# Edge-weighted graph aggregation followed by a top-2 mixture-of-experts feed-forward layer

A Trainium2 kernel in Tile, and a series of changes to it. Each change is traced through the code, then its result is given.

The first phase turns windows of sorted edges into adjacency columns, and `dense` multiplies these on TensorE with the normalised features and router logits in `xn_sb`; `add` collects the products in `acc`. The second phase picks two experts per node, lists the rows of each expert by tiles of 128, and writes records to `xr_d` and the residual to `y_d`. Experts then run in slots: `load_slot` fetches weights and rows, `head` transposes and scales the rows, `layer_1` and `layer_2` apply the expert, and `put_y` adds the result to `y_d` by an indirect DMA. Three early slots and the slots that are certain to exist run unconditionally, further whole and half slots run under nested `tc.If`, and the final slots write their rows straight to `out`. Within `manual_schedule` the listed engines keep the code's order, while semaphores for data and for tile slots are generated from the accesses.

## The inputs

The reference program's inputs, by name, type and shape:

~~~text
x: float32 [2048, 256]
src: int32 [67584]
dst: int32 [67584]
edge_weight: float32 [67584]
node_vec1: float32 [2048, 1]
L0_ffn_Wr: float32 [256, 8]
L0_ffn_br: float32 [8]
L0_ffn_ln_g: float32 [8, 256]
L0_ffn_ln_b: float32 [8, 256]
L0_ffn_W1: float32 [8, 256, 1024]
L0_ffn_b1: float32 [8, 1024]
L0_ffn_W2: float32 [8, 1024, 256]
L0_ffn_b2: float32 [8, 256]
~~~

## The kernel

This version passes the check below. Parts that the changes do not touch are left out, as marked.

~~~python
from contextlib import ExitStack
from functools import partial
import concourse.bass as bass
import concourse.tile as tile
from concourse import mybir
from concourse._compat import with_exitstack
from concourse.bass import ds
from concourse.masks import make_identity
F32 = mybir.dt.float32
BF16 = mybir.dt.bfloat16
F16 = mybir.dt.float16
I32 = mybir.dt.int32
AF = mybir.ActivationFunctionType
OP = mybir.AluOpType
AX = mybir.AxisListType
PSUM = bass.MemoryType.PSUM
DRAM = bass.MemoryType.DRAM
WAITS = mybir.DependencyInfo(mybir.DependencyClass.Sync, mybir.DependencyReason.DATA)
P = 128
EPS = 1e-5
@with_exitstack
def kernel_body(
# ... lines 23 to 38 left out
):
    nc = tc.nc
    N, D = x.shape
    NE, _, H = W1.shape
    E = src.shape[0]
    NB = N // P
    EJ = E // P
    KD = D // P
    KH = H // P
    GC = 2
    NG = N // GC
    GQ = NG // P
    RK = NB * GC
    GB = P // GC
    GH = GB // 2
    QP = P // RK
    CB = 4
    TS = 256
    TT = TS // P
    SURE = (2 * N // P - NE) // TT
    NF = (2 * N // P + NE - 1) // TT
    NU = NF + NE
    DX = D + NE
    RW = D + 4
    AHEAD = 2
    EARLY = 3
    consts = ctx.enter_context(tc.tile_pool(name="consts", bufs=1))
    small = ctx.enter_context(tc.tile_pool(name="small", bufs=2))
    dram = ctx.enter_context(tc.tile_pool(name="dram", bufs=1, space=DRAM))
    gnn = ctx.enter_context(ExitStack())
    xpool = gnn.enter_context(tc.tile_pool(name="xpool", bufs=1))
    first_i = xpool.tile([P, 1], I32, name="first_i")
    nc.sync.dma_start(first_i, dst.rearrange("(p j) -> p j", p=P)[:, 0:1])
    acc = consts.tile([P, NB, DX], F32, name="acc")
    xv = x.rearrange("(b p) d -> p b d", p=P)
    xn_sb = xpool.tile([P, NB, DX], F32, name="xn_sb")
# ... lines 75 to 77 left out
    nv_rows = small.tile([NB, P], F32, name="nv_rows", bufs=1)
    nc.sync.dma_start(nv_rows, node_vec1.rearrange("(b p) o -> b (p o)", p=P))
    b1_rows = small.tile([NE * KH, P], F32, name="b1_rows", bufs=1)
    nc.sync.dma_start(b1_rows, b1.rearrange("e (c p) -> (e c) p", p=P))
    g_rows = small.tile([NE * KD, P], F32, name="g_rows", bufs=1)
    nc.sync.dma_start(g_rows, ln_g.rearrange("e (k p) -> (e k) p", p=P))
    be_rows = small.tile([NE * KD, P], F32, name="be_rows", bufs=1)
    nc.sync.dma_start(be_rows, ln_b.rearrange("e (k p) -> (e k) p", p=P))
    wr_sb = consts.tile([P, KD, NE], F32, name="wr_sb")
    nc.scalar.dma_start(wr_sb, Wr.rearrange("(k p) e -> p k e", p=P))
    br_sb = consts.tile([P, NE], F32, name="br_sb")
    nc.scalar.dma_start(br_sb, bass.AP(tensor=br.tensor, offset=br.offset, ap=[[0, P], [1, NE]]))
    ident = consts.tile([P, P], F32, name="ident")
    make_identity(nc, ident)
    jp = consts.tile([P, P], I32, name="jp")
    nc.gpsimd.iota(jp, pattern=[[1, P]], base=0, channel_multiplier=-1)
    before = consts.tile([P, P], BF16, name="before")
    nc.vector.tensor_scalar(before, jp, 0.0, None, op0=OP.is_gt)
    ones = consts.tile([P, P], F32, name="ones")
    nc.vector.memset(ones, 1.0)
    ones_b = consts.tile([P, P], BF16, name="ones_b")
    nc.vector.memset(ones_b, 1.0)
    iota_p = consts.tile([P, P], F32, name="iota_p")
    nc.gpsimd.iota(iota_p, pattern=[[1, P]], base=0, channel_multiplier=0,
                   allow_small_or_imprecise_dtypes=True)
    eps_sb = consts.tile([P, 1], F32, name="eps_sb")
    nc.vector.memset(eps_sb, EPS)
    eps2_sb = consts.tile([P, 1], F32, name="eps2_sb")
    nc.vector.memset(eps2_sb, EPS * EPS)
    tok1 = consts.tile([P, NB, 4], F16, name="tok1")
    nc.gpsimd.iota(tok1, pattern=[[P, NB], [0, 4]], base=1, channel_multiplier=1,
                   allow_small_or_imprecise_dtypes=True)
    spare_r = consts.tile([P, TT], F32, name="spare_r")
    nc.gpsimd.iota(spare_r, pattern=[[P, TT]], base=N, channel_multiplier=1,
                   allow_small_or_imprecise_dtypes=True)
    seen = consts.tile([P, NE], F32, name="seen")
    nc.gpsimd.iota(seen, pattern=[[NB, NE]], base=0, channel_multiplier=0,
                   allow_small_or_imprecise_dtypes=True)
    lists = consts.tile([P, P], F32, name="lists")
    slot_e = consts.tile([P, NU], F32, name="slot_e")
    tile_0 = consts.tile([P, TT, NU], F32, name="tile_0")
    slot_i = consts.tile([1, NU + 2], I32, name="slot_i")
    xr_d = dram.tile([N + TS, RW], F32, name="xr_d")
    y_d = dram.tile([N + TS, D], F32, name="y_d")
    cols_d = dram.tile([NE, P, KH + 2 * KD], F32, name="cols_d")
    none = consts.tile([P, RW], F32, name="none")
    nc.vector.memset(none, 0.0)
    nc.vector.memset(none[:, D:D + 2], -1.0)
    iota_b = consts.tile([P, P], BF16, name="iota_b")
    nc.vector.tensor_copy(iota_b, iota_p)
    iota_h = consts.tile([P, P], F16, name="iota_h")
    nc.vector.tensor_copy(iota_h, iota_p)
    col0 = consts.tile([P, GQ], F32, name="col0")
    nc.gpsimd.iota(col0, pattern=[[GC * P, GQ]], base=0, channel_multiplier=GC,
                   allow_small_or_imprecise_dtypes=True)
    col16 = consts.tile([P, GQ], F32, name="col16")
    nc.vector.tensor_scalar(col16, col0, -float(NB), None, op0=OP.mult)
    colm = consts.tile([P, GQ], F32, name="colm")
    nc.vector.tensor_scalar(colm, col0, -1.0, -0.5, op0=OP.mult, op1=OP.add)
    colp = consts.tile([P, GQ], F32, name="colp")
    nc.vector.tensor_scalar(colp, col0, 1.0, -0.5, op0=OP.mult, op1=OP.add)
    c15 = consts.tile([P, 1], F32, name="c15")
    nc.vector.memset(c15, 1.5)
    cols_1 = gnn.enter_context(tc.tile_pool(name="cols_1", bufs=CB))
    ps_s = gnn.enter_context(tc.tile_pool(name="ps_s", bufs=2, space=PSUM))
    edges = gnn.enter_context(ExitStack())
    cols_0 = edges.enter_context(tc.tile_pool(name="cols_0", bufs=CB))
    pool = lambda name, bufs, **k: edges.enter_context(tc.tile_pool(name=name, bufs=bufs, **k))
# ... lines 146 to 149 left out
    used_q = find.tile([P, GQ], F32, name="used_q")
    blk = find.tile([P, GQ], F32, name="blk")
    blk_i = find.tile([P, GQ], I32, name="blk_i")
    mid = find.tile([P, GQ], F32, name="mid")
    at = find.tile([P, GQ], F32, name="at")
    at_i = find.tile([P, GQ], I32, name="at_i")
    def find_blocks(pf, q0, q1):
        less = find.tile([P, GQ, P], F32, name="less")
        l = less[:, q0:q1, :]
        nc.vector.tensor_tensor(l, pf[:, None, :].to_broadcast([P, q1 - q0, P]),
                                col0[:, q0:q1, None].to_broadcast([P, q1 - q0, P]), OP.is_lt)
        nc.vector.tensor_reduce(blk[:, q0:q1], l, AX.X, OP.add)
        nc.vector.tensor_scalar(blk[:, q0:q1], blk[:, q0:q1], -1.0, 0.0, op0=OP.add, op1=OP.max)
        nc.vector.tensor_copy(blk_i[:, q0:q1], blk[:, q0:q1])
        nc.vector.tensor_scalar(mid[:, q0:q1], blk[:, q0:q1], float(EJ), EJ / 2, op0=OP.mult,
                                op1=OP.add)
    def get_run(q):
        runs[q] = find.tile([P, EJ], I32, name="run", bufs=3)
        nc.gpsimd.indirect_dma_start(
            out=runs[q],
            out_offset=None,
            in_=dst.rearrange("(p j) -> p j", p=P),
            in_offset=bass.IndirectOffsetOnAxis(ap=blk_i[:, q:q + 1], axis=0),
        )
    def count_before(q):
        sign = find.tile([P, EJ], BF16, name="sign")
        nc.scalar.activation(sign, runs[q], AF.Sign, bias=colp[:, q:q + 1], scale=-1.0,
                             accum_out=at[:, q:q + 1])
    def get_win(q):
# ... lines 179 to 182 left out
        for name, t, dt in (("s", src, I32), ("d", dst, I32), ("w", edge_weight, F32)):
            w = find.tile([P, P], dt, name=f"win_{name}", bufs=3)
# ... lines 185 to 191 left out
    def block_stats(bn, mv, t, blocks):
        for b in blocks:
            nc.vector.bn_stats(bn[:, b, :], t[:, b, :D])
            nc.vector.bn_aggr(mv[:, b, :], bn[:, b, :])
# ... lines 196 to 206 left out
    def keys_of(q):
        s_i, d_i, _ = wins[q]
        cl = prep.tile([P, P], F32, name="cl")
        nc.scalar.activation(cl, d_i, AF.Identity, bias=col16[:, q:q + 1], scale=float(NB))
        b_i = prep.tile([P, P], I32, name="b_i")
        nc.vector.tensor_scalar(b_i, s_i, 7, None, op0=OP.arith_shift_right)
        f = prep.tile([P, 2, P], F32, name="f")
        nc.vector.scalar_tensor_tensor(f[:, 0, :], b_i, -float(P), s_i, op0=OP.mult, op1=OP.add)
        nc.vector.tensor_tensor(f[:, 1, :], cl, b_i, OP.add)
        return f
    def turn_keys(q, f):
        pk = ps_k.tile([P, 3, P], F32, name="pk")
# ... lines 219 to 221 left out
        w2 = keys.tile([P, P, 3, 2], BF16, name="w2")
        nc.scalar.copy(w2[:, :, 0, :], pk[:, 2, :, None].to_broadcast([P, P, 2]))
        k2 = keys.tile([P, 2, P, 2], BF16, name="k2")
# ... lines 225 to 227 left out
        own = prep.tile([P, P], F32, name="own")
# ... lines 229 to 231 left out
    def next_part(q, i):
        k2, w2, rest = parts[q]
        r = prep.tile([P, P], F32, name=f"r{i}")
        nc.vector.tensor_tensor(r, rest, w2[:, :, i - 1, 0], OP.subtract)
        nc.scalar.copy(w2[:, :, i, :], r[:, :, None].to_broadcast([P, P, 2]))
        parts[q] = (k2, w2, r)
    def make_hots(n):
        k2, w2, _ = parts[n // 4]
        g = n % 4
        hl = hotl.tile([P, GH, P], BF16, name="hl")
        nc.vector.tensor_tensor(hl.rearrange("p g (n t) -> p g n t", t=2),
                                two(k2[:, 0], g, P), pair(P), OP.is_equal)
        eq = hotr.tile([P, GH, RK], BF16, name="eq")
        nc.vector.tensor_tensor(eq.rearrange("p g (n t) -> p g n t", t=2),
                                two(k2[:, 1], g, RK), pair(RK), OP.is_equal)
        hr = hotr.tile([P, GH, 3, RK], BF16, name="hr")
# ... lines 248 to 253 left out
    def make_cols(n, hl, hr):
        cb, h = n // 2, n % 2
        if h == 0:
            ads[cb] = dram.tile([P, NB, P], F32, name="ad", bufs=CB)
        ad_v = ads[cb].rearrange("(m j) b r -> (j b) m r", m=GB // QP)
        ar = rowsp.tile([P, GH // QP, P], F32, name="ar")
        for m0 in range(0, GH // QP, 4):
            pa = ps_a.tile([P, 4, P], F32, name="pa")
# ... lines 262 to 270 left out
        if h == 1:
            acs[cb] = (cols_0, cols_1)[cb // CB % 2].tile([P, NB, P], F32, name="ac")
            nc.sync.dma_start(acs[cb], ads[cb])
    def dense(g, b):
        pa = ps_s.tile([P, 2, 512], F32, name="py1")
        for i in range(2):
            for c in range(CB):
                nc.tensor.matmul(pa[:, i, :DX], acs[g * CB + c][:, b + i, :],
                                 xn_sb[:, g * CB + c, :], start=(c == 0), stop=(c == CB - 1))
        return b, pa
    def add(b, pa):
        nc.vector.tensor_add(acc[:, b:b + 2, :], acc[:, b:b + 2, :], pa[:, :, :DX])
    ads, acs = {}, {}
    ET = mybir.EngineType
    ALL = {ET.DVE, ET.Pool, ET.PE, ET.Activation, ET.SP}
    with tc.manual_schedule(engines=ALL):
        first = find.tile([P, 1], F32, name="first")
        nc.vector.tensor_copy(first, first_i)
        diag = find.tile([P, P], F32, name="diag")
        nc.vector.tensor_scalar(diag, ident, first, None, op0=OP.mult)
        pf = ps_s.tile([P, 2, 512], F32, name="py1")[:, 0, :P]
# ... lines 292 to 296 left out
        bn = small.tile([P, NB, 6], F32, name="bn", bufs=1)
        mv = small.tile([P, NB, 2], F32, name="mv", bufs=1)
# ... lines 299 to 314 left out
        NH = 2 * NB
        for n in range(NH):
# ... lines 317 to 337 left out
            if g >= 0 and k < 2 * CB - 1:
                for b in range(2 * k, 2 * k + (4 if k == 2 * CB - 2 else 2), 2):
                    late.append(dense(g, b))
            if f is not None:
                turn_keys(q + 2, f)
            if n == 0:
                block_stats(bn, mv, acc, range(10, NB))
                sd = small.tile([P, NB], F32, name="sd", bufs=1)
                nc.scalar.activation(sd, mv[:, :, 1], AF.Sqrt, bias=eps_sb, scale=1.0)
                rs = small.tile([P, NB], F32, name="rs", bufs=1)
                nc.vector.reciprocal(rs, sd)
                shift = small.tile([P, NB], F32, name="shift", bufs=1)
                nc.vector.scalar_tensor_tensor(shift, mv[:, :, 0], -1.0, rs, op0=OP.mult,
                                               op1=OP.mult)
            if n == 1:
                tr = ps_k.tile([P, 3, P], F32, name="pk").rearrange("p a b -> p (a b)")
                nt = NE * KH + 2 * NE * KD + NB
                cols = consts.tile([P, nt], F32, name="cols")
                o = 0
                for rows in (b1_rows, g_rows, be_rows, nv_rows):
                    m = rows.shape[0]
                    nc.tensor.transpose(tr[:, o:o + m], rows, ident[:m, :m])
                    o += m
                for k in range(KD):
# ... lines 362 to 365 left out
                by_e = consts.tile([P, NE, KH + 2 * KD], F32, name="by_e")
# ... lines 367 to 372 left out
                wc = consts.tile([P, KD, NE], F32, name="wc")
# ... lines 374 to 376 left out
            if 2 <= n < 6:
                for b in range(4 * (n - 2), 4 * (n - 1)):
                    nc.scalar.activation(xn_sb[:, b, :D], acc[:, b, :D], AF.Identity,
                                         bias=shift[:, b:b + 1], scale=rs[:, b:b + 1])
            if 4 <= n < 8:
                b0 = 4 * (n - 4)
                pl = ps_s.tile([P, 2, 512], F32, name="py1")
                for b in range(4):
                    for k in range(KD):
                        nc.tensor.matmul(pl[:, 0, b * NE:(b + 1) * NE], xT[:, 2 * b + k, :],
                                         wc[:, k, :], start=(k == 0), stop=(k == KD - 1))
                nc.scalar.copy(xn_sb[:, b0:b0 + 4, D:],
                               pl[:, 0, :4 * NE].rearrange("p (b e) -> p b e", e=NE))
            if 3 <= n < 7:
                b0 = 4 * (n - 3)
                pt = ps_s.tile([P, 2, 512], F32, name="py1").rearrange("p a (b r) -> p (a b) r",
                                                                       r=P)
                for b in range(4):
                    for k in range(KD):
                        nc.tensor.transpose(pt[:, 2 * b + k, :],
                                            xn_sb[:, b0 + b, k * P:(k + 1) * P], ident)
                xT = rowsp.tile([P, GH // QP, P], F32, name="ar")
                nc.scalar.copy(xT, pt)
# ... lines 400 to 403 left out
            if n == 8:
                less_m = small.tile([P, NB], F32, name="less_m", bufs=1)
# ... lines 406 to 409 left out
                nc.sync.dma_start(xr_d[N:, :].rearrange("(t p) c -> p t c", p=P),
                                  none[:, None, :].to_broadcast([P, TT, RW]))
                nc.sync.dma_start(y_d[N:, :].rearrange("(t p) d -> p t d", p=P),
                                  none[:, None, :D].to_broadcast([P, TT, D]))
            if n == NH - 3:
                used = small.tile([P, 1], F32, name="used", bufs=1)
                nc.vector.tensor_reduce(used, used_q, AX.X, OP.add)
                used_i = small.tile([1, 1], I32, name="used_i", bufs=1)
                pu = ps_k.tile([P, 3, P], F32, name="pk")[:, 0, :1]
# ... lines 419 to 428 left out
    xn_d = dram.tile([N, DX], F32, name="xn_d")
    last_g = NB // CB - 1
    with tc.If(n_used < E):
# ... lines 432 to 441 left out
        with tc.tile_pool(name="any", bufs=2) as anyp, tc.tile_pool(
            name="ps_any", bufs=2, space=PSUM
        ) as ps_any:
            off = anyp.tile([P, NB], F32, name="off", bufs=1)
            nc.gpsimd.iota(off, pattern=[[-P, NB]], base=0, channel_multiplier=0,
                           allow_small_or_imprecise_dtypes=True)
            with tc.For_i(0, E // P, 1) as t:
                cells = []
                for name, a, dt in (("s_t", src, I32), ("d_t", dst, I32),
                                    ("w_t", edge_weight, F32)):
                    cell = anyp.tile([P, 1], dt, name=name)
# ... lines 453 to 455 left out
                g = anyp.tile([P, DX], F32, name="g")
# ... lines 457 to 462 left out
                s_f = anyp.tile([P, 1], F32, name="s_f")
                nc.vector.tensor_copy(s_f, s_t)
                s_b = anyp.tile([P, NB], F32, name="s_b")
                nc.vector.tensor_scalar(s_b, off, s_f, None, op0=OP.add)
                for b in range(NB):
                    hot = anyp.tile([P, P], F32, name="hot")
                    nc.vector.tensor_scalar(hot, iota_p, s_b[:, b:b + 1], w_t, op0=OP.is_equal,
                                            op1=OP.mult)
                    ps = ps_any.tile([P, DX], F32, name="ps")
                    nc.tensor.matmul(ps, hot, g, start=True, stop=True)
                    nc.vector.tensor_add(acc[:, b, :], acc[:, b, :], ps)
    right = lambda name, bufs, **k: ctx.enter_context(
        tc.tile_pool(name=name, bufs=bufs, side="right", reuse_waits="tile", **k))
    NA = 10
    wpool = right("wpool", 1)
    slotp = right("slot", 2)
    ps_x = ctx.enter_context(tc.tile_pool(name="ps_x", bufs=1, side="right", space=PSUM))
    ps_r = ctx.enter_context(tc.tile_pool(name="ps_r", bufs=1, side="right", space=PSUM))
    route_s = ctx.enter_context(ExitStack())
    route = route_s.enter_context(
        tc.tile_pool(name="route", bufs=2, side="right", reuse_waits="tile"))
    def new_set(pool, i, n=TT):
        return (
            pool.tile([P, n, RW], F32, name=f"xs{i}"),
            pool.tile([P, KD, H], F32, name=f"w1_{i}"),
            pool.tile([P, KH, D], F32, name=f"w2_{i}"),
            pool.tile([P, KH + 2 * KD], F32, name=f"ec{i}"),
            pool.tile([P, D], F32, name=f"b2_{i}"),
        )
    def new_head(pool, i, n=TT):
        return (
            pool.tile([P, KD, n * P], F32, name=f"xeT{i}"),
            pool.tile([P, n], F32, name=f"wt{i}"),
            pool.tile([P, n, D], F32, name=f"b2w{i}"),
        )
    class Slot:
        def __init__(self, i, n, set_, to, head_, early=False):
            self.i, self.n, self.set, self.to, self.head, self.early = i, n, set_, to, head_, early
    sets = [new_set(wpool, i) for i in range(AHEAD + 1)]
    tos = [wpool.tile([P, TT], I32, name=f"to_i{i}") for i in range(AHEAD + 7)]
    heads = [new_head(wpool, i) for i in range(2)]
    LAST = SURE - EARLY - 2
    whole = []
    for i in range(EARLY + NF):
        k = i - EARLY if i - EARLY < LAST else i - EARLY + 2
        if k < NF:
            whole.append(Slot(k if i >= EARLY else i, TT, i % len(sets), i % (AHEAD + 2), i % 2,
                              i < EARLY))
    finals = [Slot(LAST + i, TT, 3 + i, AHEAD + 2 + i, 2 + i) for i in range(2)]
    halves = [Slot(NF + i, 1, 5 + i if i < 2 else (i - 2) % 3, AHEAD + 4 + i % 3, 4 + i % 2)
              for i in range(NE)]
    with tc.manual_schedule(engines=ALL - {ET.Pool}):
        listed = ps_r.tile([P, 2, P], F32, name="listed")
        counts = ps_r.tile([P, 4, 16, NE], F32, name="counts")
        lists_0 = route.tile([P, P], F32, name="lists_0", bufs=1)
        squares = route.tile([P, NB], F32, name="squares", bufs=1)
        def square(b):
            sq = route.tile([P, D], F32, name="sq")
            nc.scalar.activation(sq, acc[:, b, :D], AF.Square, bias=less_m[:, b:b + 1], scale=1.0,
                                 accum_out=squares[:, b:b + 1])
        def batch(i, b, n):
            return {"i": i, "b": b, "n": n, "full": [P, n, NE]}
        def wide(s, t):
            return t[:, :, None].to_broadcast(s["full"])
        def roots(s):
            s["sd"] = sd2 = route.tile([P, 2, s["n"]], F32, name=f"sd2{s['i']}", bufs=1)
            sq = squares[:, s["b"]:s["b"] + s["n"]]
            nc.scalar.activation(sd2[:, 0, :], sq, AF.Sqrt, bias=eps_sb, scale=1.0 / D)
            nc.scalar.activation(sd2[:, 1, :], sq, AF.Sqrt, bias=eps2_sb, scale=(1.0 + EPS) / D)
        def scales(s):
            b0 = s["b"]
            s["r"] = r = route.tile([P, 2, s["n"]], F32, name=f"r{s['i']}", bufs=1)
            nc.vector.reciprocal(r, s["sd"])
            ms = route.tile([P, s["n"]], F32, name=f"ms{s['i']}", bufs=1)
            nc.vector.tensor_mul(ms, less_m[:, b0:b0 + s["n"]], r[:, 1, :])
            s["rec"] = rec = route.tile([P, s["n"], RW], F32, name=f"rec{s['i']}", bufs=1)
            for j in range(s["n"]):
                nc.scalar.activation(rec[:, j, :D], acc[:, b0 + j, :D], AF.Identity,
                                     bias=ms[:, j:j + 1], scale=r[:, 1, j:j + 1])
            nc.sync.dma_start(y_d[:N, :].rearrange("(b p) d -> p b d", p=P)[:, b0:b0 + s["n"], :],
                              acc[:, b0:b0 + s["n"], :D])
        def logits(s):
            s["z"] = z = route.tile(s["full"], F32, name=f"z{s['i']}", bufs=1)
            nc.vector.tensor_mul(z, acc[:, s["b"]:s["b"] + s["n"], D:], wide(s, s["r"][:, 0, :]))
            nc.vector.tensor_add(z, z, br_sb[:, None, :].to_broadcast(s["full"]))
            s["top"] = route.tile([P, 2, s["n"]], F32, name=f"top{s['i']}", bufs=1)
            s["hit"] = route.tile([P, s["n"], 2, NE], F32, name=f"hit{s['i']}", bufs=1)
        def best(s, i):
# ... lines 551 to 553 left out
            other = route.tile(s["full"], F32, name=f"other{s['i']}", bufs=1)
# ... lines 555 to 562 left out
        def count(s):
            hit = s["hit"]
            s["sel"] = sel = route.tile(s["full"], BF16, name=f"sel{s['i']}", bufs=1)
            nc.vector.tensor_add(sel, hit[:, :, 0, :], hit[:, :, 1, :])
            seen_b = route.tile([P, NE], BF16, name=f"seen_b{s['i']}", bufs=1)
            nc.vector.tensor_copy(seen_b, seen)
            s["seen"] = seen_b
            more = route.tile([P, NE], F32, name=f"more{s['i']}", bufs=1)
            nc.vector.tensor_reduce(more, sel.rearrange("p b e -> p e b"), AX.X, OP.add)
            nc.vector.tensor_add(seen, seen, more)
            s["seen_t"] = seen_t = route.tile([P, NE], BF16, name=f"seen_t{s['i']}", bufs=1)
            nc.vector.tensor_copy(seen_t, seen)
        def sum_counts(s):
            sel, seen_b = s["sel"], s["seen"]
            s["pc"] = pc = counts[:, s["i"], :s["n"], :]
            nc.tensor.matmul(pc, before, sel, start=True, stop=False)
            nc.tensor.matmul(pc, ones_b, seen_b[:, None, :].to_broadcast(s["full"]), start=False,
                             stop=False)
            for d in range(1, s["n"]):
                nc.tensor.matmul(pc[:, d:, :], ones_b, sel[:, :s["n"] - d, :], start=False,
                                 stop=(d == s["n"] - 1))
            s["all"] = counts[:, 2 + s["i"], 0, :]
            nc.tensor.matmul(s["all"], ones_b, s["seen_t"], start=True, stop=True)
        def shares(s):
            top = s["top"]
            s["odds"] = e = route.tile([P, s["n"]], F32, name=f"e{s['i']}", bufs=1)
            nc.vector.tensor_sub(e, top[:, 1, :], top[:, 0, :])
            nc.scalar.activation(e, e, AF.Exp)
        def set_shares(s):
            e, rec = s["odds"], s["rec"]
            both = route.tile([P, s["n"]], F32, name=f"both{s['i']}", bufs=1)
            nc.vector.tensor_scalar(both, e, 1.0, None, op0=OP.add)
            nc.vector.reciprocal(rec[:, :, D + 2], both)
            nc.vector.tensor_mul(rec[:, :, D + 3], e, rec[:, :, D + 2])
            nc.sync.dma_start(
                xr_d[:N, :].rearrange("(b p) c -> p b c", p=P)[:, s["b"]:s["b"] + s["n"], :], rec)
        def places(s):
            at_e = route.tile([P, s["n"], 2, NE], F32, name=f"at_e{s['i']}", bufs=1)
            nc.vector.tensor_tensor(at_e, s["hit"],
                                    s["pc"][:, :, None, :].to_broadcast([P, s["n"], 2, NE]), OP.mult)
            place = route.tile([P, s["n"] * 2], F32, name=f"place{s['i']}", bufs=1)
            nc.vector.tensor_reduce(place, at_e.rearrange("p b i e -> p (b i) e"), AX.X, OP.add)
            place_i = route.tile([P, s["n"] * 2], I32, name=f"place_i{s['i']}", bufs=1)
            nc.vector.tensor_copy(place_i, place)
            spots_i = route.tile([P, 2, s["n"] * 2], I32, name=f"spots_i{s['i']}", bufs=1)
            nc.vector.tensor_scalar(spots_i[:, 0], place_i, P - 1, None, op0=OP.bitwise_and)
            nc.vector.tensor_scalar(spots_i[:, 1], place_i, 7, None, op0=OP.arith_shift_right)
            s["spots"] = spots = route.tile([P, 2, s["n"] * 2, 2], F16, name=f"spots{s['i']}", bufs=1)
            nc.vector.tensor_copy(spots, spots_i[:, :, :, None].to_broadcast([P, 2, s["n"] * 2, 2]))
        def enlist(s):
# ... lines 613 to 616 left out
            in_lo = route.tile([P, 2 * NA, P], F16, name="in_lo", bufs=1)[:, :n, :]
            nc.vector.tensor_tensor(split(in_lo), s["spots"][:, 0, :, None, :].to_broadcast(hot),
                                    each, OP.is_equal)
            in_hi = route.tile([P, 2 * NA, P], F16, name="in_hi", bufs=1)[:, :n, :]
# ... lines 621 to 626 left out
        def list_rows(s):
            in_lo, in_hi = s["in"]
            n = s["n"] * 2
            for m in range(n):
                nc.tensor.matmul(listed[:, s["i"], :], in_lo[:, m, :], in_hi[:, m, :],
                                 start=(m == 0), stop=(m == n - 1))
        def choose(s):
            pos = route.tile([P, NA], F32, name="pos", bufs=1)
            nc.vector.scalar_tensor_tensor(pos, s["pc"][:, :, 0], 1.0, s["sel"][:, :, 0],
                                           op0=OP.add, op1=OP.mult)
            for h in range(2):
                j = slice(h * NA // 2, (h + 1) * NA // 2)
                n = [P, NA // 2, TS]
                nc.vector.tensor_tensor(chosen[:, j, :], pos[:, j, None].to_broadcast(n),
                                        place1[:, None, :].to_broadcast(n), OP.is_equal)
        def choose_rows(s):
            pt = ps_x.tile([P, KD, TS], F32, name="px")
            for j in range(NA):
                for k in range(KD):
                    nc.tensor.matmul(pt[:, k, :], s["rec"][:, j, k * P:(k + 1) * P],
                                     chosen[:, j, :], start=(j == 0 and k == 0),
                                     stop=(j == NA - 1 and k == KD - 1))
            return pt
        def early(ps):
            nc.vector.tensor_tensor(flags[:, 1:1 + EARLY], ps[:, :EARLY], enough[:, :EARLY],
                                    OP.is_ge)
            tk = route.tile([P, EARLY, TT], F32, name="tk_0", bufs=1)
            nc.vector.tensor_tensor(
                tk, listed[:, 0, :].rearrange("p (e t) -> p e t", e=NE)[:, :EARLY, :TT],
                flags[:, 1:1 + EARLY, None].to_broadcast([P, EARLY, TT]), OP.mult)
            to = route.tile([P, EARLY, TT], F32, name="to_0", bufs=1)
# ... lines 658 to 665 left out
        def slots(ps):
            small_t = lambda name, dt=F32: route.tile([P, NE], dt, name=name, bufs=1)
# ... lines 668 to 670 left out
            nc.vector.tensor_scalar(tiles_i, tiles_i, 7, None, op0=OP.arith_shift_right)
            odd_i = small_t("odd_i", I32)
            nc.vector.tensor_scalar(odd_i, tiles_i, 1, None, op0=OP.bitwise_and)
            tiles = route.tile([P, NE + 1], F32, name="tiles", bufs=1)
            nc.vector.tensor_copy(tiles[:, :NE], tiles_i)
            n_of = route.tile([P, 2, NE], F32, name="n_of", bufs=1)
# ... lines 677 to 681 left out
            upto = route.tile([P, 2, NE], F32, name="upto", bufs=1)
            skip = route.tile([P, 2, NE], F32, name="skip", bufs=1)
# ... lines 684 to 690 left out
            past = route.tile([P, NU, NE - 1], F32, name="past", bufs=1)
            spans = ((0, slice(0, NF)), (1, slice(NF, NU)))
            for i, r in spans:
                n = [P, r.stop - r.start, NE - 1]
# ... lines 695 to 706 left out
            skipped = route.tile([P, NU], F32, name="skipped", bufs=1)
            nc.vector.tensor_reduce(skipped, past, AX.X, OP.add)
            nc.vector.scalar_tensor_tensor(skipped[:, :NF], flag[:, :1].to_broadcast([P, NF]),
                                           float(TT), skipped[:, :NF], op0=OP.mult, op1=OP.add)
            nc.vector.scalar_tensor_tensor(skipped[:, NF:], tiles[:, :1].to_broadcast([P, NE]),
                                           -1.0, skipped[:, NF:], op0=OP.add, op1=OP.add)
            nc.vector.tensor_tensor(tile_0, tile_0,
                                    skipped[:, None, :].to_broadcast([P, TT, NU]), OP.add)
        nc.gpsimd.iota(tile_0[:, :, :NF], pattern=[[1, TT], [TT, NF]], base=0,
                       channel_multiplier=0, allow_small_or_imprecise_dtypes=True)
        nc.gpsimd.iota(tile_0[:, :, NF:], pattern=[[1, TT], [1, NE]], base=0,
                       channel_multiplier=0, allow_small_or_imprecise_dtypes=True)
        over = route.tile([P, NE], F32, name="over", bufs=1)
        nc.gpsimd.iota(over, pattern=[[-N, NE]], base=P - 1, channel_multiplier=0,
                       allow_small_or_imprecise_dtypes=True)
        enough = route.tile([P, NE], F32, name="enough", bufs=1)
        nc.gpsimd.iota(enough, pattern=[[N, NE]], base=TS, channel_multiplier=0,
                       allow_small_or_imprecise_dtypes=True)
        flags = route.tile([P, 1 + NE + 1], F32, name="flags", bufs=1)
        nc.vector.memset(flags, 0.0)
        place1 = route.tile([P, TS], F32, name="place1", bufs=1)
        nc.gpsimd.iota(place1, pattern=[[1, TS]], base=1, channel_multiplier=0,
                       allow_small_or_imprecise_dtypes=True)
        chosen = route.tile([P, NA, TS], F32, name="chosen", bufs=1)
        def get_weights(s, e1, e2, e3, e4):
            xs, w1, w2, ec, b2r = sets[s.set]
            nc.sync.dma_start(ec, e2.rearrange("o p c -> p (o c)"))
            nc.sync.dma_start(w1, e1.rearrange("o (k p) h -> p (o k) h", p=P))
            nc.sync.dma_start(w2, e3.rearrange("o (c p) d -> p (o c) d", p=P))
            nc.sync.dma_start(b2r, e4.to_broadcast([P, D]))
        def get_rows(s, into=None, rows=None, n=N + TS):
            for t in range(s.n):
                nc.gpsimd.indirect_dma_start(
                    out=(sets[s.set][0] if into is None else into)[:, t, :],
                    out_offset=None,
                    in_=(xr_d if rows is None else rows)[:n, :],
                    in_offset=bass.IndirectOffsetOnAxis(ap=tos[s.to][:, t:t + 1], axis=0),
                    bounds_check=n - 1,
                    oob_is_err=False,
                )
        def load_slot(s):
            e = ds(offs[s.i], 1)
            tk = slotp.tile([P, TT], F32, name="tk")
            for t in range(s.n):
                pick = slotp.tile([P, P], F32, name="pick", bufs=1)
                nc.vector.scalar_tensor_tensor(pick, iota_p, tile_0[:, t, s.i:s.i + 1], lists,
                                               op0=OP.is_equal, op1=OP.mult,
                                               accum_out=tk[:, t:t + 1])
            to = slotp.tile([P, TT], F32, name="to")
            nc.vector.scalar_tensor_tensor(to[:, :s.n], tk[:, :s.n], 0.5, spare_r[:, :s.n],
                                           op0=OP.is_lt, op1=OP.mult)
            nc.vector.scalar_tensor_tensor(tos[s.to][:, :s.n], tk[:, :s.n], -1.0, to[:, :s.n],
                                           op0=OP.add, op1=OP.max)
            get_weights(s, W1[e], cols_d[e], W2[e], b2[e])
            get_rows(s)
        def head(s):
            xs = sets[s.set][0]
            pt = ps_x.tile([P, KD, TS], F32, name="px")
            for t in range(s.n):
                for k in range(KD):
                    nc.tensor.transpose(pt[:, k, t * P:(t + 1) * P],
                                        xs[:, t, k * P:(k + 1) * P], ident)
            scale_rows(s, pt)
            set_weights(s)
        def scale_rows(s, pt):
            ec = sets[s.set][3]
            xeT = heads[s.head][0]
            for k in range(KD):
                nc.vector.tensor_scalar(xeT[:, k, :], pt[:, k, :s.n * P], ec[:, KH + k:KH + k + 1],
                                        ec[:, KH + KD + k:KH + KD + k + 1],
                                        op0=OP.mult, op1=OP.add)
        def set_weights(s):
            xs, w1, w2, ec, b2r = sets[s.set]
            xeT, wt, b2w = heads[s.head]
            expert = (iota_p if s.early else slot_e)[:, s.i:s.i + 1]
            mine = slotp.tile([P, TT, 2], F32, name="mine")[:, :s.n, :]
            nc.vector.tensor_scalar(mine, xs[:, :s.n, D:D + 2], expert, None, op0=OP.is_equal)
            wr = slotp.tile([P, TT, 2], F32, name="wr")[:, :s.n, :]
            nc.vector.tensor_mul(wr, mine, xs[:, :s.n, D + 2:D + 4])
            nc.vector.tensor_reduce(wt, wr, AX.X, OP.add)
            for t in range(s.n):
                nc.scalar.activation(b2w[:, t, :], b2r, AF.Copy, scale=wt[:, t:t + 1])
        def layer_1(s, between={}):
            xs, w1, w2, ec, b2r = sets[s.set]
            xeT = heads[s.head][0]
            hT = slotp.tile([P, KH, TS], F32, name="hT")
            for c in range(KH):
                if c in between:
                    between[c]()
                ph = ps_h.tile([P, TS], F32, name="ph")[:, :s.n * P]
                for k in range(KD):
                    nc.tensor.matmul(ph, w1[:, k, c * P:(c + 1) * P], xeT[:, k, :],
                                     start=(k == 0), stop=(k == KD - 1))
                nc.scalar.activation(hT[:, c, :s.n * P], ph, AF.Gelu, bias=ec[:, c:c + 1],
                                     scale=1.0)
            return hT
        def layer_2(s, hT, put, between={}):
            w2 = sets[s.set][2]
            xeT, wt, b2w = heads[s.head]
            for t in range(s.n):
                if t in between:
                    between[t]()
                py = ps_y.tile([P, D], F32, name="py")
                for c in range(KH):
                    nc.tensor.matmul(py, hT[:, c, t * P:(t + 1) * P], w2[:, c, :],
                                     start=(c == 0), stop=(c == KH - 1))
                ys = slotp.tile([P, D], F32, name="ys", bufs=4)
                nc.vector.scalar_tensor_tensor(ys, py, wt[:, t:t + 1], b2w[:, t, :], op0=OP.mult,
                                               op1=OP.add)
                put(s, t, ys)
        def put_y(s, t, ys):
            st = nc.gpsimd.indirect_dma_start(
                out=y_d[:, :],
                out_offset=bass.IndirectOffsetOnAxis(ap=tos[s.to][:, t:t + 1], axis=0),
                in_=ys,
                in_offset=None,
                compute_op=OP.add,
            )
            group = f"slot{s.early}{s.i}"
            tc.declare_no_dep(st.ins, group=group, reason="rows are unique in a slot")
            tc.add_to_no_dep_group(group, st.ins)
        def put_out(s, t, ys):
            st = nc.gpsimd.indirect_dma_start(
                out=out,
                out_offset=bass.IndirectOffsetOnAxis(ap=tos[s.to][:, t:t + 1], axis=0),
                in_=ys,
                in_offset=None,
                bounds_check=N - 1,
                oob_is_err=False,
            )
            tc.declare_no_dep(st.ins, group=f"last{s.i}", reason="rows are unique in a slot")
            tc.add_to_no_dep_group(f"last{s.i}", st.ins)
        def run_slot(s, nxt, *more, between={}):
            for m in more:
                load_slot(m)
            hT = layer_1(s, between)
            if nxt is not None:
                head(nxt)
            layer_2(s, hT, put_y)
        for u in range(EARLY):
            nc.vector.tensor_copy(sets[u][0], none[:, None, :].to_broadcast([P, TT, RW]))
            get_weights(whole[u], W1[u:u + 1], cols_d[u:u + 1], W2[u:u + 1], b2[u:u + 1])
        NP = NB // 2
        first_b, last_b = batch(0, 0, NA), batch(1, NA, NB - NA)
        warm = route.tile([P, 1], F32, name="warm", bufs=1)
# ... lines 852 to 872 left out
        ps_h = ctx.enter_context(tc.tile_pool(name="ps_h", bufs=3, space=PSUM))
        ps_y = ctx.enter_context(tc.tile_pool(name="ps_y", bufs=2, space=PSUM))
# ... lines 875 to 878 left out
        pt = choose_rows(first_b)
        scale_rows(whole[0], pt)
        list_rows(first_b)
        hT = layer_1(whole[0])
        early(first_b["all"])
        scales(last_b)
# ... lines 885 to 889 left out
        count(last_b)
        set_weights(whole[0])
        head(whole[1])
        layer_2(whole[0], hT, put_y, {1: lambda: sum_counts(last_b)})
        places(last_b)
        enlist(last_b)
        slots(last_b["all"])
        set_shares(last_b)
        hT = layer_1(whole[1], {4: lambda: list_rows(last_b)})
        nc.vector.tensor_tensor(lists, listed[:, 1, :], lists_0, OP.add)
        _, offs = nc.values_load_multi_w_load_instructions(
            slot_i[0:1, :NU], engines=[mybir.EngineType.SP], min_val=0, max_val=NE - 1,
            skip_runtime_bounds_check_because="a count of at most NE - 1 ends",
        )
        load_slot(whole[EARLY])
        head(whole[2])
        layer_2(whole[1], hT, put_y)
        run_slot(whole[2], whole[3], whole[4])
        route_s.close()
        more_w = ctx.enter_context(tc.tile_pool(name="more_w", bufs=1, reuse_waits="tile"))
        sets += [new_set(more_w, i, TT if i < 5 else 1) for i in range(3, 7)]
        heads += [new_head(more_w, i, TT if i < 4 else 1) for i in range(2, 6)]
        y_rows = [more_w.tile([P, TT, D], F32, name=f"y_rows{i}") for i in range(2)]
        nc.vector.memset(y_rows[1], 0.0)
        extra = [finals[0], finals[1], halves[0], halves[1]]
        for u in range(3, SURE - 2):
            k = u - (SURE - 2) + len(extra) + 1
            run_slot(whole[u], whole[u + 1], whole[u + 2], *(extra[k:k + 1] if k >= 0 else []),
                     between={4: partial(head, extra[k - 1])} if k > 0 else {})
    _, (n_whole, n_half) = nc.values_load_multi_w_load_instructions(
        slot_i[0:1, NU:NU + 2], min_val=0, max_val=NF,
        skip_runtime_bounds_check_because="the sums of the experts' slots",
    )
    at = lambda ss, i: ss[i] if i < len(ss) else None
    with ExitStack() as nest:
        for u in range(SURE - 2, len(whole)):
            s = whole[u]
            nest.enter_context(tc.If(n_whole > s.i))
            with tc.manual_schedule(engines=ALL - {ET.Pool}):
                run_slot(s, at(whole, u + 1), *whole[u + 2:u + 3])
    with ExitStack() as nest:
        for u, s in enumerate(halves):
            nest.enter_context(tc.If(n_half > s.i - NF))
            with tc.manual_schedule(engines=ALL - {ET.Pool}):
                if u > 1:
                    head(s)
                run_slot(s, None, *halves[u + 2:u + 3])
    with tc.manual_schedule(engines=ALL - {ET.Pool}):
        for q in range(4):
            r = slice(q * N // 4, (q + 1) * N // 4)
            nc.sync.dma_start(out[r, :], y_d[r, :])
        for f, y, rows, n in zip(finals, y_rows, (y_d, out), (N + TS, N)):
            get_rows(f, y, rows, n)
            hT = layer_1(f)
            b2w = heads[f.head][2]
            nc.vector.tensor_add(b2w, b2w, y)
            layer_2(f, hT, put_out)
_INS = ["x", "src", "dst", "edge_weight", "node_vec1", "L0_ffn_Wr", "L0_ffn_br", "L0_ffn_ln_g",
        "L0_ffn_ln_b", "L0_ffn_W1", "L0_ffn_b1", "L0_ffn_W2", "L0_ffn_b2"]
def kernel(**inputs):
    import numpy as np
    import concourse.bacc as bacc
    from concourse.bass_utils import run_bass_kernel_spmd
    nc = bacc.Bacc("TRN2", target_bir_lowering=False, num_devices=1)
    arrays, args = {}, []
    for name in _INS:
        a = np.ascontiguousarray(inputs[name])
        arrays[f"in_{name}"] = a
        args.append(nc.dram_tensor(f"in_{name}", a.shape, mybir.dt.from_np(a.dtype),
                                   kind="ExternalInput").ap())
    args.append(nc.dram_tensor("out_0", (2048, 256), F32, kind="ExternalOutput").ap())
    with tile.TileContext(nc) as tc:
        kernel_body(tc, *args)
    r = run_bass_kernel_spmd(nc, [arrays], core_ids=[0])
    return r.results[0]["out_0"]
~~~

## The check

Each version is built for the chip and then run in the instruction-level simulator with its race detector on. The run must end, and the outputs must be finite and agree with the reference within bounds. A version can fail by a data race (a PSUM bank conflict among them), a semaphore race, a deadlock, NaN or inf, wrong values, a read of memory that it has not written, or a refusal by the build. The simulator fills memory that was never written with NaN and refuses most reads of bytes that still belong to an earlier tile. Tile gives a tile its slot at its first write; tiles of one tag take their slots in the order in which the code first writes them, while other ready work may be reordered; a deadlock over slots is found when the kernel is built.

## Change 1, to the kernel above

~~~diff
--- before.py
+++ after.py
@@ -810,7 +810,7 @@
                 for c in range(KH):
                     nc.tensor.matmul(py, hT[:, c, t * P:(t + 1) * P], w2[:, c, :],
                                      start=(c == 0), stop=(c == KH - 1))
-                ys = slotp.tile([P, D], F32, name="ys", bufs=4)
+                ys = slotp.tile([P, D], F32, name="ys")
                 nc.vector.scalar_tensor_tensor(ys, py, wt[:, t:t + 1], b2w[:, t, :], op0=OP.mult,
                                                op1=OP.add)
                 put(s, t, ys)
~~~

The change drops `bufs=4` from the `ys` tile in `layer_2`, so `ys` takes the two buffers that `slotp` gives by default. Two things are to be checked: whether each `ys` slot is rewritten only after the `indirect_dma_start` of `put_y` or `put_out` that reads it has finished, and whether two slots let every engine's fixed order proceed without a cycle of waits.

`layer_2` makes one `ys` per `t`, two for a whole slot. VectorE's `scalar_tensor_tensor` writes it, and its one reader is the Pool-queue DMA of `put_y` or `put_out`. A slot is released only after every accessor of its tile. For a DMA that is the full completion count, which the Trainium skill (page "DMA: Bandwidth & Descriptors") gives as 16 for all data landed. The third `ys` thus waits for the first transfer. The group in `declare_no_dep` holds only stores, so VectorE's write keeps its wait.

In `run_slot(whole[u], ...)` the two `ys` writes wait for both `put_y` of `whole[u - 1]`. Those need their own `ys`, a `tos` entry and older writes of `y_d`, all earlier in the code. Rows for `whole[u + 2]` go into set `(u + 2) % 3`, last used by `whole[u - 1]`, which was headed two calls back. Pool is not fixed, but a gather becomes ready only after VectorE's `tos` write, behind the earlier `ys` writes. `py` is freed by `ys`. Every wait points backwards, so no circle closes.

Verdict: it passes the check.

Result: the version passed the check.

## Change 2, on top of change 1

~~~diff
--- before.py
+++ after.py
@@ -1,5 +1,4 @@
 from contextlib import ExitStack
-from functools import partial
 import concourse.bass as bass
 import concourse.tile as tile
 from concourse import mybir
@@ -499,17 +498,17 @@
         def __init__(self, i, n, set_, to, head_, early=False):
             self.i, self.n, self.set, self.to, self.head, self.early = i, n, set_, to, head_, early
     sets = [new_set(wpool, i) for i in range(AHEAD + 1)]
-    tos = [wpool.tile([P, TT], I32, name=f"to_i{i}") for i in range(AHEAD + 7)]
+    tos = [wpool.tile([P, TT], I32, name=f"to_i{i}") for i in range(AHEAD + 6)]
     heads = [new_head(wpool, i) for i in range(2)]
-    LAST = SURE - EARLY - 2
+    LAST = SURE - EARLY - 1
     whole = []
     for i in range(EARLY + NF):
-        k = i - EARLY if i - EARLY < LAST else i - EARLY + 2
+        k = i - EARLY if i - EARLY < LAST else i - EARLY + 1
         if k < NF:
             whole.append(Slot(k if i >= EARLY else i, TT, i % len(sets), i % (AHEAD + 2), i % 2,
                               i < EARLY))
-    finals = [Slot(LAST + i, TT, 3 + i, AHEAD + 2 + i, 2 + i) for i in range(2)]
-    halves = [Slot(NF + i, 1, 5 + i if i < 2 else (i - 2) % 3, AHEAD + 4 + i % 3, 4 + i % 2)
+    final = Slot(LAST, TT, 3, AHEAD + 2, 2)
+    halves = [Slot(NF + i, 1, 4 if i == 0 else (i - 1) % 3, AHEAD + 3 + i % 3, 3 + i % 2)
               for i in range(NE)]
     with tc.manual_schedule(engines=ALL - {ET.Pool}):
         listed = ps_r.tile([P, 2, P], F32, name="listed")
@@ -834,12 +833,12 @@
                 bounds_check=N - 1,
                 oob_is_err=False,
             )
-            tc.declare_no_dep(st.ins, group=f"last{s.i}", reason="rows are unique in a slot")
-            tc.add_to_no_dep_group(f"last{s.i}", st.ins)
-        def run_slot(s, nxt, *more, between={}):
+            tc.declare_no_dep(st.ins, group="last", reason="rows are unique in a slot")
+            tc.add_to_no_dep_group("last", st.ins)
+        def run_slot(s, nxt, *more):
             for m in more:
                 load_slot(m)
-            hT = layer_1(s, between)
+            hT = layer_1(s)
             if nxt is not None:
                 head(nxt)
             layer_2(s, hT, put_y)
@@ -907,22 +906,21 @@
         run_slot(whole[2], whole[3], whole[4])
         route_s.close()
         more_w = ctx.enter_context(tc.tile_pool(name="more_w", bufs=1, reuse_waits="tile"))
-        sets += [new_set(more_w, i, TT if i < 5 else 1) for i in range(3, 7)]
-        heads += [new_head(more_w, i, TT if i < 4 else 1) for i in range(2, 6)]
-        y_rows = [more_w.tile([P, TT, D], F32, name=f"y_rows{i}") for i in range(2)]
-        nc.vector.memset(y_rows[1], 0.0)
-        extra = [finals[0], finals[1], halves[0], halves[1]]
-        for u in range(3, SURE - 2):
-            k = u - (SURE - 2) + len(extra) + 1
-            run_slot(whole[u], whole[u + 1], whole[u + 2], *(extra[k:k + 1] if k >= 0 else []),
-                     between={4: partial(head, extra[k - 1])} if k > 0 else {})
+        sets += [new_set(more_w, 3), new_set(more_w, 4, 1)]
+        heads += [new_head(more_w, 2), new_head(more_w, 3, 1), new_head(more_w, 4, 1)]
+        y_rows = more_w.tile([P, TT, D], F32, name="y_rows")
+        for u in range(3, SURE - 1):
+            extra = {SURE - 4: [final], SURE - 3: [halves[0]]}.get(u, [])
+            run_slot(whole[u], whole[u + 1], whole[u + 2], *extra)
+        head(final)
+        head(halves[0])
     _, (n_whole, n_half) = nc.values_load_multi_w_load_instructions(
         slot_i[0:1, NU:NU + 2], min_val=0, max_val=NF,
         skip_runtime_bounds_check_because="the sums of the experts' slots",
     )
     at = lambda ss, i: ss[i] if i < len(ss) else None
     with ExitStack() as nest:
-        for u in range(SURE - 2, len(whole)):
+        for u in range(SURE - 1, len(whole)):
             s = whole[u]
             nest.enter_context(tc.If(n_whole > s.i))
             with tc.manual_schedule(engines=ALL - {ET.Pool}):
@@ -931,19 +929,16 @@
         for u, s in enumerate(halves):
             nest.enter_context(tc.If(n_half > s.i - NF))
             with tc.manual_schedule(engines=ALL - {ET.Pool}):
-                if u > 1:
-                    head(s)
-                run_slot(s, None, *halves[u + 2:u + 3])
+                run_slot(s, at(halves, u + 1), *halves[u + 1:u + 2])
     with tc.manual_schedule(engines=ALL - {ET.Pool}):
         for q in range(4):
             r = slice(q * N // 4, (q + 1) * N // 4)
             nc.sync.dma_start(out[r, :], y_d[r, :])
-        for f, y, rows, n in zip(finals, y_rows, (y_d, out), (N + TS, N)):
-            get_rows(f, y, rows, n)
-            hT = layer_1(f)
-            b2w = heads[f.head][2]
-            nc.vector.tensor_add(b2w, b2w, y)
-            layer_2(f, hT, put_out)
+        get_rows(final, y_rows, y_d)
+        hT = layer_1(final)
+        b2w = heads[final.head][2]
+        nc.vector.tensor_add(b2w, b2w, y_rows)
+        layer_2(final, hT, put_out)
 _INS = ["x", "src", "dst", "edge_weight", "node_vec1", "L0_ffn_Wr", "L0_ffn_br", "L0_ffn_ln_g",
         "L0_ffn_ln_b", "L0_ffn_W1", "L0_ffn_b1", "L0_ffn_W2", "L0_ffn_b2"]
 def kernel(**inputs):
~~~

The change keeps one final slot instead of two, loads and heads each half slot one step ahead, and renumbers `sets`, `tos` and `heads` accordingly. Two things are to be checked: whether preparing `halves[u + 1]` leaves intact every buffer `halves[u]` still reads, and whether the unconditional slots, `final` and the conditional slots from `SURE - 1` cover each slot index exactly once.

`halves[0]` has set 4, and `halves[i]` after it set `(i - 1) % 3`, `tos` entry `5 + i % 3` and head `3 + i % 2`. Iteration `u` loads and heads `halves[u + 1]`: set `u % 3` against `(u - 1) % 3` or 4, different `tos` entries among 5, 6 and 7, and heads 3 and 4 in turn. Nothing that `halves[u]` reads is touched. `final` keeps set 3, `tos` entry 4 and head 2 to itself; the eight `tos`, five `sets` and five `heads` cover every index. `halves[0]` is loaded at `u` = 9 and headed after the loop.

With `NE` = 8 (128 columns of `lists`, 16 per expert), `SURE` is 12, `NF` 19 and `LAST` 8. `whole[3]` to `whole[10]` are slots 0 to 7, run by `range(3, SURE - 1)`. `final` is slot 8. `whole[11]` to `whole[20]` are slots 9 to 18, and the conditional loop starts at 11, with `whole[11]` headed and `whole[12]` loaded by the call at `u` = 10. Each index appears once, and the nine unconditional slots equal `SURE - EARLY`.

Verdict: it passes the check.

Result: the version passed the check.

## Change 3, on top of change 2

~~~diff
--- before.py
+++ after.py
@@ -920,7 +920,7 @@
     )
     at = lambda ss, i: ss[i] if i < len(ss) else None
     with ExitStack() as nest:
-        for u in range(SURE - 1, len(whole)):
+        for u in range(SURE - 2, len(whole)):
             s = whole[u]
             nest.enter_context(tc.If(n_whole > s.i))
             with tc.manual_schedule(engines=ALL - {ET.Pool}):
~~~

The change starts the loop of conditional whole slots at `SURE - 2` instead of `SURE - 1`. Two things are to be checked: whether `sets` and `heads` hold the matching slot's data at each conditional `run_slot`, and whether each slot of `whole` adds its rows to `y_d` through `put_y` exactly once across the unconditional and conditional loops.

`SURE` is 12 (`NE` = 8, as `lists` has 128 columns and `seen` gives each expert 16), and `LAST` is 8, so `whole[10]` is slot 7. It is loaded at `u` = 8 into set 1 and `tos[2]` and headed at `u` = 9 into `heads[0]`. The next writers would be `whole[13]` for set 1, `whole[14]` for `tos[2]` and `whole[12]` for `heads[0]`, all in later conditional calls. `head(final)` and `head(halves[0])` use heads 2 and 3. When the conditional loop enters at 10, every buffer of `whole[10]` is thus intact, and loading `whole[12]` and heading `whole[11]` again repeats the same values.

The unconditional loop, `range(3, SURE - 1)`, already runs `u` = 10 and ends in two `put_y`. The conditional loop calls `run_slot(whole[10], ...)` again under `n_whole > 7`, which holds because slots up to 8 are certain. `put_y` has `compute_op=OP.add`, so it adds rather than replaces. Each second-call `ys` reuses the slot that the first call's store of the same `t` read, so that add has landed. The rows of slot 7 carry their expert's share twice.

Verdict: it gives wrong values.

Result: the version gave wrong values.

~~~text
output 0 (2048, 256): relative error 2.195e-02 (under 2e-2 is asked for); farthest at (322, 219): -0.7642278671264648 for 1.503277063369751
~~~
